# A change to a kernel

A Trainium2 kernel in Tile for eight cores. Each change is traced through the code before it is run; then its result is given, and at the end why.

## The inputs

From the reference program:

~~~python
kernel_name = 'mk_pixart_seq_d2_seqx_r8_ae5c6a'
~~~

The reference program's inputs, by name, type and shape, before any split over the cores:

~~~text
x: bfloat16 [4, 512, 128]
cond_1024: bfloat16 [4, 128]
ctx_1024: bfloat16 [4, 77, 128]
L0_xcond_ln_gamma: bfloat16 [128]
L0_xcond_ln_beta: bfloat16 [128]
L0_xcond_Wq: bfloat16 [128, 128]
L0_xcond_Wk: bfloat16 [128, 128]
L0_xcond_Wv: bfloat16 [128, 128]
L0_xcond_router_W: bfloat16 [384, 3]
L0_xcond_router_b: bfloat16 [3]
L0_xcond_e_w1: bfloat16 [3, 384, 256]
L0_xcond_e_b1: bfloat16 [3, 256]
L0_xcond_e_w2: bfloat16 [3, 256, 128]
L0_xcond_e_b2: bfloat16 [3, 128]
L0_xcond_gate_w1: bfloat16 [384, 128]
L0_xcond_gate_b1: bfloat16 [128]
L0_xcond_gate_w2: bfloat16 [128, 128]
L0_xcond_gate_b2: bfloat16 [128]
L0_xcond_out_w: bfloat16 [128, 128]
L0_xcond_out_b: bfloat16 [128]
L1_xcond_W_mod: bfloat16 [128, 768]
L1_xcond_b_mod: bfloat16 [768]
L1_xcond_W_qkv: bfloat16 [128, 384]
L1_xcond_b_qkv: bfloat16 [384]
L1_xcond_W_proj: bfloat16 [128, 128]
L1_xcond_b_proj: bfloat16 [128]
L1_xcond_W_qc: bfloat16 [128, 128]
L1_xcond_b_qc: bfloat16 [128]
L1_xcond_W_kvc: bfloat16 [128, 256]
L1_xcond_b_kvc: bfloat16 [256]
L1_xcond_W_cproj: bfloat16 [128, 128]
L1_xcond_b_cproj: bfloat16 [128]
L1_xcond_W_mlp1: bfloat16 [128, 512]
L1_xcond_b_mlp1: bfloat16 [512]
L1_xcond_W_mlp2: bfloat16 [512, 128]
L1_xcond_b_mlp2: bfloat16 [128]
~~~

## The kernel

This version passes the check below.

~~~python
import concourse.tile as tile
import concourse.bass as bass
from concourse import mybir
from concourse.libnrt import (
    PhysicalAddress,
    get_dma_mask_from_physical,
    logical_to_physical_core_id,
)
FP = mybir.dt.float32
BF = mybir.dt.bfloat16
A = mybir.ActivationFunctionType
O = mybir.AluOpType
X = mybir.AxisListType.X
XY = mybir.AxisListType.XY
ENG = mybir.EngineType
EPS_HI = 9.98377799987793e-07
EPS_LO = 1e-6 - EPS_HI
_B3 = ("core_a", "core_b")
SET_EXP = "natural_log_exp_and_others"
SET_SILU = "silu_and_others"
SET_GELU = "gelu_apprx_tanh_and_others"
def input_shard_spec():
    return {
        "x": (_B3, "hbm", None),
        "cond_1024": (_B3, None),
        "ctx_1024": (_B3, None, None),
    }
def _phys(arm, r):
    return logical_to_physical_core_id(
        arm.logical - arm.logical % 8 + r, arm.node_id_4, trn_type="TRN2"
    )
def _mask(a, b):
    return get_dma_mask_from_physical(a, b) & 0xFFFF
def kernel(tc, ins, outs):
    nc = tc.nc
    out = outs[0]
    P0 = "L0_xcond_"
    P1 = "L1_xcond_"
    NS = mybir.DependencyInfo(mybir.DependencyClass.NoSync, mybir.DependencyReason.DATA)
    from contextlib import ExitStack
    with ExitStack() as es:
        sb = es.enter_context(tc.sbuf_pool(name="sb", bufs=1))
        def T(name, shape, dt=BF):
            return sb.tile(shape, dt, name=name, tag=name)
        V, S, G, PE = nc.vector, nc.scalar, nc.gpsimd, nc.tensor
        sy = nc.sync
        set_table = S.preload_act_table_set
        act = S.activation
        def mm(o, l, r, start=True, stop=True, chk=False):
            return PE.matmul(o, lhsT=l, rhs=r, start=start, stop=stop, skip_group_check=chk)
        xn_par = T("xn_par", [128, 256])
        gat = T("gat", [128, 8, 2, 128])
        cc = es.enter_context(
            tc.collective(replica_groups=[list(range(8))], shared_outs=[xn_par[:], gat[:]], sems=3)
        )
        def load(eng, name, shape, src):
            t = T(name, shape)
            eng.dma_start(out=t[:], in_=src)
            return t
        def col(name):
            return ins[name].rearrange("(p o) -> p o", o=1)
        def row(name):
            return ins[name].rearrange("(o p) -> o p", o=1)
        x_sb = load(sy, "x_sb", [128, 2, 128], ins["x"][0].rearrange("(p t) f -> p t f", t=2))
        ctx = load(sy, "ctx", [77, 128], ins["ctx_1024"][0])
        gb = T("gb", [128, 2])
        sy.dma_start(out=gb[:, 0:1], in_=col(P0 + "ln_gamma"))
        sy.dma_start(out=gb[:, 1:2], in_=col(P0 + "ln_beta"))
        wk = load(sy, "wk", [128, 128], ins[P0 + "Wk"][:, :])
        wq = load(sy, "wq", [128, 128], ins[P0 + "Wq"][:, :])
        wv = load(sy, "wv", [128, 128], ins[P0 + "Wv"][:, :])
        w1 = [T("w1_%d" % k, [128, 3, 256]) for k in range(3)]
        def load_w1(k):
            sy.dma_start(out=w1[k][:], in_=ins[P0 + "e_w1"][:, k * 128 : k * 128 + 128, :].rearrange("e p r -> p e r"))
        load_w1(1)
        rw = load(sy, "rw", [128, 3, 3], ins[P0 + "router_W"].rearrange("(k p) e -> p k e", p=128))
        load_w1(2)
        load_w1(0)
        gw1 = load(sy, "gw1", [128, 3, 128], ins[P0 + "gate_w1"].rearrange("(k p) f -> p k f", p=128))
        w2 = T("w2", [128, 3, 2, 128])
        sy.dma_start(
            out=w2[:].rearrange("p e k h -> p e (k h)"),
            in_=ins[P0 + "e_w2"].rearrange("e (p k) h -> p e (k h)", k=2),
        )
        wmod = load(sy, "wmod", [128, 768], ins[P1 + "W_mod"][:, :])
        gw2 = load(sy, "gw2", [128, 128], ins[P0 + "gate_w2"][:, :])
        ow = load(sy, "ow", [128, 128], ins[P0 + "out_w"][:, :])
        wqkv = load(sy, "wqkv", [128, 384], ins[P1 + "W_qkv"][:, :])
        wproj = load(sy, "wproj", [128, 128], ins[P1 + "W_proj"][:, :])
        wcp = load(sy, "wcp", [128, 128], ins[P1 + "W_cproj"][:, :])
        wkvc = load(sy, "wkvc", [128, 256], ins[P1 + "W_kvc"][:, :])
        wqc = load(sy, "wqc", [128, 128], ins[P1 + "W_qc"][:, :])
        wm1 = load(sy, "wm1", [128, 512], ins[P1 + "W_mlp1"][:, :])
        wm2 = load(sy, "wm2", [128, 4, 128], ins[P1 + "W_mlp2"].rearrange("(p k) f -> p k f", k=4))
        es.enter_context(tc.manual_schedule(engines={ENG.PE, ENG.Activation, ENG.DVE, ENG.Pool}))
        set_table(SET_EXP)
        ones = T("ones", [128, 256])
        V.memset(ones[:], 1.0)
        ident = T("ident", [128, 128])
        G.affine_select(
            out=ident[:], in_=ones[:, :128], pattern=[[-1, 128]],
            compare_op=O.is_equal, fill=0.0, base=0, channel_multiplier=1,
        )
        eps5 = T("eps5", [128, 1], FP)
        V.memset(eps5[:], 1e-5)
        eps6 = T("eps6", [128, 1], FP)
        V.memset(eps6[:], 1e-6)
        vte = T("vte", [128, 78])
        V.memset(vte[:, 0:1], 0.0)
        cond_e = T("cond_e", [128, 78])
        V.memset(cond_e[:], 0.0)
        br2 = T("br2", [128, 384])
        V.memset(br2[:], 0.0)
        pn = T("pn", [128, 2, 79])
        V.memset(pn[:, :, 0:1], 1.0)
        V.memset(pn[:, :, 78:79], 1.0)
        onesm = T("onesm", [128, 128])
        V.memset(onesm[:], 1.0 / 128.0)
        ebase = T("ebase", [128, 6], FP)
        V.memset(ebase[:], 2.718281828459045)
        e0r = T("e0r", [128, 128])
        V.memset(e0r[:], 0.0)
        V.memset(e0r[0:1, :], 1.0)
        onez = T("onez", [128, 4, 32])
        V.memset(onez[:], 0.0)
        for j in range(4):
            V.memset(onez[:, j, 8 * j : 8 * j + 8], 1.0)
        cnd_b = T("cnd_b", [128, 1])
        G.dma_start(out=cnd_b[:], in_=ins["cond_1024"].rearrange("o p -> p o"))
        vw = T("vw", [79, 899])
        G.dma_start(out=vw[78:79, 768:771], in_=row(P0 + "router_b"))
        G.dma_start(out=vw[78:79, 0:768], in_=ins[P0 + "e_b1"].rearrange("(o e) r -> o (e r)", o=1))
        G.dma_start(out=vw[78:79, 771:899], in_=row(P0 + "gate_b1"))
        G.dma_start(out=br2[0:1, :], in_=ins[P0 + "e_b2"].rearrange("(o e) r -> o (e r)", o=1))
        brow = T("brow", [11, 128])
        brow2 = T("brow2", [6, 128])
        def bias_rows(t, lst):
            pos = 0
            for nm_, k in lst:
                G.dma_start(out=t[pos : pos + k, :], in_=ins[nm_].rearrange("(k p) -> k p", k=k))
                pos += k
        bias_rows(brow, ((P0 + "gate_b2", 1), (P0 + "out_b", 1), (P1 + "b_mod", 6), (P1 + "b_qkv", 3)))
        pp = es.enter_context(tc.psum_pool(name="pp", bufs=1))
        def pre(name, shape, dt=FP):
            return pp.tile(shape, dt, name=name, tag="pre", bufs=1)
        with tc.psum_pool(name="ps1", bufs=1) as ps:
            def cp(name, shape, dt=FP):
                return ps.tile(shape, dt, name=name, tag="c", bufs=2)
            def hp(name, shape, dt=FP):
                return ps.tile(shape, dt, name=name, tag="h", bufs=4)
            dum = ps.tile([128, 512], FP, name="dum", tag="dum", bufs=1)
            def dummyw(n):
                for _ in range(n):
                    mm(dum[:], ones[:, 0:128], ones[:].rearrange("p (o f) -> p o f", o=1).to_broadcast([128, 2, 256]),
                       True, True, True)
            def dum256(n):
                for _ in range(n):
                    mm(dum[:, 0:256], onesm[:], ones[:], True, True, True)
            dummyw(7)
            st = T("st", [128, 2, 6], FP)
            mv = T("mv", [128, 2, 2], FP)
            rs0 = T("rs0", [128, 2], FP)
            xh = T("xh", [128, 2, 128])
            for t in range(2):
                V.bn_stats(st[:, t, :], x_sb[:, t, :])
            for t in range(2):
                V.bn_aggr(mv[:, t, :], st[:, t, :])
            act(rs0[:], mv[:, :, 1], A.Ln, bias=eps5[:, 0:1])
            act(rs0[:], rs0[:], A.Exp, scale=-0.5)
            cst = T("cst", [128, 6], FP)
            cmv = T("cmv", [128, 2], FP)
            crs = T("crs", [128, 1], FP)
            chx = T("chx", [128, 128])
            V.bn_stats(cst[:77], ctx[:])
            V.bn_aggr(cmv[:77], cst[:77])
            epst = T("epst", [128, 256])
            V.memset(epst[:], 0.0)
            V.memset(epst[0:1, :], EPS_HI)
            V.memset(epst[32:33, :], EPS_LO)
            p_ct = pre("p_ct", [128, 77], BF)
            PE.transpose(p_ct[:, :], ctx[:, :], ident[:77, :77])
            ctxT = T("ctxT", [128, 77])
            S.copy(ctxT[:], p_ct[:])
            for t in range(2):
                V.tensor_scalar(
                    xh[:, t, :], x_sb[:, t, :], mv[:, t, 0:1], rs0[:, t : t + 1], O.subtract, O.mult
                )
            p_k = hp("p_k", [128, 77])
            mm(p_k[:], wk[:], ctxT[:])
            p_nx = [cp("p_nx%d" % t, [128, 128], BF) for t in range(2)]
            PE.transpose(p_nx[0][:], xh[:, 0, :], ident[:])
            p_wq = hp("p_wq", [128, 128], BF)
            PE.transpose(p_wq[:], wq[:], ident[:])
            PE.transpose(p_nx[1][:], xh[:, 1, :], ident[:])
            kT0 = T("kT0", [128, 77])
            S.copy(kT0[:], p_k[:])
            wqT = T("wqT", [128, 128])
            S.copy(wqT[:], p_wq[:])
            cv = T("cv", [128, 3], FP)
            V.tensor_copy(cv[:, 0:2], gb[:])
            gam, bet, cnd = cv[:, 0:1], cv[:, 1:2], cv[:, 2:3]
            nxT = T("nxT", [128, 256])
            for t in range(2):
                V.tensor_scalar(nxT[:, t * 128 : t * 128 + 128], p_nx[t][:], gam, bet, O.mult, O.add)
            p_kq = hp("p_kq", [128, 77])
            mm(p_kq[:], wqT[:], kT0[:])
            p_vt = hp("p_vt", [128, 77])
            mm(p_vt[:], wv[:], ctxT[:])
            kq = T("kq", [128, 77])
            S.mul(kq[:], p_kq[:], 128.0 ** -0.5)
            act(crs[:77], cmv[:77, 1:2], A.Ln, bias=eps6[:77, 0:1])
            act(crs[:77], crs[:77], A.Exp, scale=-0.5)
            V.tensor_copy(vte[:, 1:78], p_vt[:])
            cen = T("cen", [128, 128])
            V.tensor_scalar(cen[:], ident[:], -1.0 / 128.0, None, O.add)
            p_sc = cp("p_sc", [128, 2, 128])
            for t in range(2):
                mm(p_sc[:, t, 0:77], nxT[:, t * 128 : t * 128 + 128], kq[:])
            nm = T("nm", [128, 2], FP)
            V.tensor_reduce(nm[:], p_sc[:, :, 0:77], axis=X, op=O.max, negate=True)
            V.tensor_copy(cond_e[:, 0:1], cnd_b[:])
            V.tensor_copy(cv[:, 2:3], cnd_b[:])
            sc = T("sc", [128, 1])
            sct = T("sct", [128, 2], FP)
            V.tensor_scalar(sct[:, 0:1], cnd, -80.0, None, O.max)
            pe_ = T("pe_", [128, 2, 77])
            dn = T("dn", [128, 2], FP)
            rd = T("rd", [128, 2], FP)
            for t in range(2):
                act(pe_[:, t, :], p_sc[:, t, 0:77], A.Exp, bias=nm[:, t : t + 1], accum_out=dn[:, t : t + 1])
            act(sct[:, 1:2], sct[:, 0:1], A.Exp, scale=-1.0)
            pvA = hp("pvA", [128, 512])
            pvB = hp("pvB", [128, 512])
            def vwmm(s_, k, st_):
                mm(pvA[:78, 0:512], s_[:], w1[k][:, 0:2, :].rearrange("p e r -> p (e r)"), st_, not st_, True)
                mm(pvB[:78, 0:256], s_[:], w1[k][:, 2, :], st_, not st_, True)
                mm(pvB[:78, 256:259], s_[:], rw[:, k, :], False, not st_, True)
            vwmm(vte, 1, True)
            vwmm(cond_e, 2, False)
            for t in range(2):
                V.reciprocal(rd[:, t : t + 1], dn[:, t : t + 1])
                V.tensor_scalar(pn[:, t, 1:78], pe_[:, t, :], rd[:, t : t + 1], None, O.mult)
            S.copy(vw[0:78, 512:771], pvB[:78, 0:259])
            set_table(SET_SILU)
            p_pt = cp("p_pt", [128, 256], BF)
            PE.transpose(p_pt[:79, 0:128], pn[:, 0, :], ident[:])
            V.tensor_copy(vw[0:78, 0:512], pvA[:78, :])
            pnT = T("pnT", [79, 256])
            w1v = w1[0][:].rearrange("p e (q two) -> p e two q", two=2)
            vwv = vw[:, 0:768].rearrange("p (e q two) -> p e two q", e=3, two=2)
            hT = {}
            def nx_part(e):
                hT[e] = hp("hT%d" % e, [128, 512])
                for k in range(2 if e < 3 else 1):
                    mm(hT[e][:, k * 256 : k * 256 + 256], w1v[:, e, k, :] if e < 3 else gw1[:, 0, :], nxT[:],
                       k == 0, False, True)
            def pn_part(e):
                for k in range(2 if e < 3 else 1):
                    mm(hT[e][:, k * 256 : k * 256 + 256], vwv[:, e, k, :] if e < 3 else vw[:, 771:899], pnT[:],
                       False, True, True)
            p_lg = cp("p_lg", [128, 2, 4])
            nx_part(2)
            PE.transpose(p_pt[:79, 128:256], pn[:, 1, :], ident[:])
            V.tensor_copy(pnT[:], p_pt[:79, :])
            for t in range(2):
                mm(p_lg[:, t, 0:3], nxT[:, t * 128 : t * 128 + 128], rw[:, 0, :], t == 0, False, True)
            nx_part(0)
            for t in range(2):
                mm(p_lg[:, t, 0:3], pnT[:, t * 128 : t * 128 + 128], vw[:, 768:771], False, True, True)
            pn_part(2)
            pn_part(0)
            pvC = cp("pvC", [128, 128])
            mm(pvC[:78, :], vte[:], gw1[:, 1, :], True, False)
            mm(pvC[:78, :], cond_e[:], gw1[:, 2, :], False, True)
            nx_part(1)
            pn_part(1)
            nx_part(3)
            rm = T("rm", [128, 2, 1], FP)
            V.tensor_reduce(rm[:].rearrange("p a b -> p (a b)"), p_lg[:, :, 0:3], axis=X, op=O.max, negate=True)
            rz = T("rz", [128, 2, 3], FP)
            V.tensor_tensor(rz[:], p_lg[:, :, 0:3], rm[:].to_broadcast([128, 2, 3]), O.add)
            rp = T("rp", [128, 2, 3], FP)
            G.tensor_tensor(rp[:], ebase[:].rearrange("p (a b) -> p a b", a=2), rz[:], O.pow)
            V.tensor_copy(vw[0:78, 771:899], pvC[:78, :])
            pn_part(3)
            V.tensor_scalar(sct[:, 1:2], sct[:, 1:2], 1.0, None, O.add)
            V.reciprocal(sct[:, 0:1], sct[:, 1:2])
            V.tensor_tensor(sc[:], cnd, sct[:, 0:1], O.mult)
            V.tensor_scalar(chx[:77], ctx[:], cmv[:77, 0:1], crs[:77], O.subtract, O.mult)
            p_wp = pre("p_wp", [128, 256], BF)
            PE.transpose(p_wp[:, 0:128], wproj[:], ident[:])
            PE.transpose(p_wp[:, 128:256], wcp[:], ident[:])
            wpT = T("wpT", [128, 2, 128])
            V.tensor_copy(wpT[:].rearrange("p a b -> p (a b)"), p_wp[:])
            p_cn = pre("p_cn", [128, 77], BF)
            PE.transpose(p_cn[:], chx[:77, :], ident[:77, :77])
            cnT = T("cnT", [128, 77])
            V.tensor_copy(cnT[:], p_cn[:])
            mask = T("mask", [128, 4], FP)
            V.tensor_reduce(
                mask[:], ident[:].rearrange("p (i j d) -> p j i d", i=4, j=4), axis=XY, op=O.add
            )
            hS = T("hS", [128, 4, 512])
            for e in (2, 0, 1):
                act(hS[:, e, :], hT[e][:], A.Silu)
            act(hS[:, 3, 0:256], hT[3][:, 0:256], A.Silu)
            oe = [hp("oe%d" % t, [128, 384]) for t in range(2)]
            for t in range(2):
                mm(oe[t][:], e0r[:], br2[:], True, False, True)
            for e in (2, 0, 1):
                for t in range(2):
                    for k in range(2):
                        mm(oe[t][:, e * 128 : e * 128 + 128], hS[:, e, k * 256 + t * 128 : k * 256 + t * 128 + 128],
                           w2[:, e, k, :], False, e == 1 and k == 1, True)
                if e == 2:
                    p_xT = cp("p_xT", [128, 256], BF)
                    for t in range(2):
                        PE.transpose(p_xT[:, t * 128 : t * 128 + 128], x_sb[:, t, :], ident[:])
                    dummyw(1)
                elif e == 0:
                    dummyw(1)
            p_g = hp("p_g", [128, 256])
            mm(p_g[:], gw2[:], hS[:, 3, 0:256])
            p_bc = pre("p_bc", [128, 16], BF)
            PE.transpose(p_bc[:, 0:11], brow[:, :], ident[:11, :11])
            oeS = [T("oeS%d" % t, [128, 384]) for t in range(2)]
            xT = T("xT", [128, 256])
            dg = T("dg", [128, 6, 128])
            def mkdg(t, e):
                V.tensor_scalar(dg[:, t * 3 + e, :], ident[:], rp[:, t, e : e + 1], 0.5, O.mult, O.mult)
            rsum = T("rsum", [128, 2], FP)
            V.tensor_reduce(rsum[:], rp[:], axis=X, op=O.add)
            rr = T("rr", [128, 2], FP)
            mkdg(0, 0)
            V.reciprocal(rr[:], rsum[:])
            for t in range(2):
                act(oeS[t][:], oe[t][:], A.Copy, scale=rr[:, t : t + 1])
            mkdg(0, 1)
            mkdg(0, 2)
            for e in range(3):
                mkdg(1, e)
            V.tensor_copy(xT[:], p_xT[:])
            bc = T("bc", [128, 16], FP)
            V.tensor_copy(bc[:, 0:11], p_bc[:, 0:11])
            hb = T("hb", [128, 2], FP)
            V.tensor_scalar(hb[:], bc[:, 0:2], 0.5, None, O.mult)
            p_mod = pre("p_mod", [128, 8])
            for j in range(6):
                mm(p_mod[:, j : j + 1], wmod[:, j * 128 : j * 128 + 128], sc[:], j == 0, True, True)
            dum256(2)
            p_r = cp("p_r", [128, 256])
            for t in range(2):
                for e in range(3):
                    mm(p_r[:, t * 128 : t * 128 + 128], oeS[t][:, e * 128 : e * 128 + 128],
                       dg[:, t * 3 + e, :], t == 0 and e == 0, e == 2, True)
            tg = T("tg", [128, 256], FP)
            act(tg[:], p_g[:], A.Tanh, scale=0.5, bias=hb[:, 0:1])
            set_table(SET_EXP)
            rS = T("rS", [128, 256])
            V.tensor_copy(rS[:], p_r[:])
            p_xc1 = cp("p_xc1", [128, 256])
            mm(p_xc1[:], cen[:], xT[:], True, False)
            dum256(1)
            p_r2 = hp("p_r2", [128, 256])
            mm(p_r2[:], ow[:], rS[:])
            tg1 = T("tg1", [128, 256], FP)
            V.tensor_scalar(tg1[:], tg[:], 1.0, None, O.add)
            y0 = T("y0", [128, 256])
            V.scalar_tensor_tensor(y0[:], p_r2[:], hb[:, 1:2], tg1[:], O.add, O.mult)
            mm(p_xc1[:], cen[:], y0[:], False, True)
            def ln_feat(name, xc, alloc, fill):
                pv = alloc(name + "_pv", [128, 256])
                mm(pv[:, 0:256], ones[:, 0:128], epst[:], True, False)
                sq = T(name + "_sq", [128, 256])
                S.square(sq[:], xc)
                fill(1)
                mm(pv[:, 0:256], onesm[:], sq[:], False, True)
                fill(4)
                rs = T(name + "_rs", [128, 256], FP)
                act(pv[:, 0:256], pv[:, 0:256], A.Ln)
                act(rs[:], pv[:, 0:256], A.Exp, scale=-0.5)
                xn = T(name + "_xn", [128, 256])
                return xn, rs
            xn1, rs1 = ln_feat("l1", p_xc1[:], cp, dum256)
            mod = T("mod", [128, 6], FP)
            V.tensor_tensor(mod[:], p_mod[:, 0:6], bc[:, 2:8], O.add)
            s1 = T("s1", [128, 2], FP)
            V.tensor_scalar(s1[:, 0:1], mod[:, 1:2], 1.0, None, O.add)
            V.tensor_scalar(s1[:, 1:2], mod[:, 4:5], 1.0, None, O.add)
            modb = T("modb", [128, 6])
            V.tensor_copy(modb[:], mod[:])
            gate_a = mod[:, 2:3]
            ceng = T("ceng", [128, 128])
            V.tensor_scalar(ceng[:], cen[:], gate_a, None, O.mult)
            wqkvm = T("wqkvm", [128, 384])
            V.tensor_scalar(wqkvm[:], wqkv[:], s1[:, 0:1], None, O.mult)
            p_b = pre("p_b", [128, 8])
            mm(p_b[:, 0:1], wqkv[:, 0:128], modb[:, 0:1], True, True, True)
            mm(p_b[:, 1:2], wqkv[:, 256:384], modb[:, 0:1], False, True, True)
            p_wpc = pre("p_wpc", [128, 256])
            mm(p_wpc[:, 0:128], wpT[:, 0, :], ceng[:], True, True, True)
            mm(p_wpc[:, 128:256], wpT[:, 1, :], cen[:], False, True, True)
            dum256(2)
            bcol = T("bcol", [128, 2], FP)
            V.tensor_tensor(bcol[:, 0:1], p_b[:, 0:1], bc[:, 8:9], O.add)
            V.tensor_tensor(bcol[:, 1:2], p_b[:, 1:2], bc[:, 10:11], O.add)
            bqm = T("bqm", [128, 4], FP)
            V.tensor_scalar(bqm[:], mask[:], bcol[:, 0:1], None, O.mult)
            wpC = T("wpC", [128, 2, 128])
            V.tensor_copy(wpC[:].rearrange("p a b -> p (a b)"), p_wpc[:])
            V.tensor_tensor(xn1[:], p_xc1[:], rs1[:], O.mult)
            vz = T("vz", [128, 4, 4, 4, 32])
            vcz = T("vcz", [128, 4, 4, 32])
            for c in range(2):
                G.memset(vz[:, c].rearrange("p b c d -> p (b c d)"), 0.0)
            bias_rows(brow2, ((P1 + "b_qc", 1), (P1 + "b_kvc", 2), (P1 + "b_proj", 1), (P1 + "b_cproj", 1),
                              (P1 + "b_mlp2", 1)))
            bm1 = T("bm1", [1, 512])
            G.dma_start(out=bm1[:], in_=row(P1 + "b_mlp1"))
            for arm in tc.SwitchCoreId([ENG.Pool], n=512):
                me = arm.logical % 8
                pd = _phys(arm, me ^ 1)
                cc.remote_dma(
                    xn_par[:], xn1[:], remote_sem=cc.sems[0], pid=PhysicalAddress.from_phys(pd).pnc,
                    routing_id=arm.pa.rid, dma_engine_mask=_mask(arm.pa.phys, pd),
                )
            for c in range(2, 4):
                G.memset(vz[:, c].rearrange("p b c d -> p (b c d)"), 0.0)
            G.memset(vcz[:].rearrange("p b c d -> p (b c d)"), 0.0)
            cc.wait_inc(cc.sems[0], 16, acquire=[xn_par[:]])
        ps = es.enter_context(tc.psum_pool(name="ps2", bufs=1, reuse_waits="tile"))
        def big(name, shape, dt=FP):
            return ps.tile(shape, dt, name=name, tag="big", bufs=3)
        xb = pre
        def accb(name, shape, dt=FP):
            return ps.tile(shape, dt, name=name, tag="acc", bufs=1)
        def vz_dst(tl, n, off):
            a = tl[:]
            return bass.AP(tensor=a.tensor, offset=a.offset + off,
                           ap=[[a.ap[0][0], n], [128, 4], [40, 4], [1, 8]])
        class Qm:
            def __init__(self, name, bcolv, bm, a, b):
                self.t, self.bcolv, self.bm, self.a, self.b = T(name, [128, 4, 256]), bcolv, bm, a, b
            def dve(self, j):
                V.tensor_scalar(self.t[:, j, :], self.a[:, 0:256], self.bcolv, mask[:, j : j + 1], O.add, O.mult)
            def act(self, j):
                S.activation(self.t[:, j, :], self.b[:, 0:256], A.Identity, scale=mask[:, j : j + 1],
                             bias=self.bm[:, j : j + 1])
        kT = [T("kT%d" % c, [128, 128]) for c in range(4)]
        def k_out(c, src):
            V.tensor_copy(kT[c][:], src)
        def v_out(c, src):
            V.tensor_copy(vz_dst(vz, 128, c * 512), src.rearrange("p (i j d) -> p i j d", i=4, j=4))
        pk0 = big("pk0", [128, 256])
        pqa = big("pqa", [128, 256])
        pqb = accb("pqb", [128, 256])
        pv0 = xb("pv0", [128, 256])
        qm = Qm("qm", bcol[:, 0:1], bqm, pqa, pqb)
        mm(pk0[:], wqkvm[:, 128:256], xn1[:])
        mm(pqa[:], wqkvm[:, 0:128], xn1[:])
        mm(pqb[:], wqkvm[:, 0:128], xn1[:])
        for c in range(2):
            mm(pv0[:, c * 128 : c * 128 + 128], xn1[:, c * 128 : c * 128 + 128], wqkvm[:, 256:384],
               c == 0, True, True)
        S.copy(kT[0][:], pk0[:, 0:128])
        qm.dve(0)
        qm.act(1)
        qm.dve(2)
        qm.dve(3)
        for c in range(2):
            v_out(c, pv0[:, c * 128 : c * 128 + 128])
        k_out(1, pk0[:, 128:256])
        class Attn:
            def __init__(self, name, q, kt, chunks, vsel, nk):
                self.name, self.q, self.kt, self.vsel, self.nk = name, q, kt, vsel, nk
                self.units = [(c, jp) for c in chunks for jp in range(2)]
                self.nu = len(self.units)
                self.p, self.first = {}, set()
            def S(self, u):
                c, jp = self.units[u]
                nk = self.nk
                st = [big("%s_s%d%d" % (self.name, u, h), [128, 2, 512]) for h in range(2)]
                for i in (2, 3, 0, 1):
                    mm(st[i // 2][:nk, i % 2, :], self.kt[c][32 * i : 32 * i + 32, 0:nk],
                       self.q[32 * i : 32 * i + 32, 2 * jp : 2 * jp + 2, :].rearrange("p a b -> p (a b)"))
                for h in range(2):
                    p_ = sb.tile([128, 2, 2, 256], BF, name=self.name + "p", tag="prob", bufs=5)
                    if u == self.nu - 1 and h == 1:
                        for jj in range(2):
                            act(p_[:nk, :, jj, :], st[h][:nk, :, jj * 256 : jj * 256 + 256], A.Exp, scale=8.0 ** -0.5)
                    else:
                        act(p_[:nk].rearrange("p a b c -> p (a b c)"),
                            st[h][:nk].rearrange("p a b -> p (a b)"), A.Exp, scale=8.0 ** -0.5)
                    for i in (2 * h, 2 * h + 1):
                        for jj in range(2):
                            self.p[u, i, jj] = p_[:nk, i % 2, jj, :]
            def PV(self, u):
                c, jp = self.units[u]
                last = u == self.nu - 1
                for g in ((0, 1), (2, 3)) if last else ((0, 1, 2, 3),):
                    for jj in range(2):
                        j = jp * 2 + jj
                        for w in range(2):
                            for i in g:
                                l = self.vsel(c, i, j) if w == 0 else onez[: self.nk, j, :]
                                st_ = i not in self.first
                                self.first.add(i)
                                mm(self.acc[32 * i : 32 * i + 32, w * 256 : w * 256 + 256], l,
                                   self.p[u, i, jj], st_, last and jj == 1 and w == 1, True)
            def run(self, hooks=()):
                hooks = list(hooks)
                self.S(0)
                self.acc = accb(self.name + "acc", [128, 512])
                for u in range(self.nu):
                    if u + 1 < self.nu:
                        self.S(u + 1)
                    if hooks:
                        hooks.pop(0)()
                    self.PV(u)
                return self.acc
        def normalize(name, acc):
            r = T(name + "_rd", [128, 256], FP)
            act(acc[:, 256:512], acc[:, 256:512], A.Ln)
            act(r[:], acc[:, 256:512], A.Exp, scale=-1.0)
            o = T(name + "_o", [128, 256])
            V.tensor_tensor(o[:], acc[:, 0:256], r[:], O.mult)
            return o
        L = {}
        def h_par():
            pkv = xb("pkv", [128, 512])
            mm(pkv[:, 0:256], wqkvm[:, 128:256], xn_par[:], True, True, True)
            for c in range(2):
                mm(pkv[:, 256 + c * 128 : 384 + c * 128], xn_par[:, c * 128 : c * 128 + 128], wqkvm[:, 256:384],
                   False, True, True)
            for k in range(2):
                k_out(2 + k, pkv[:, k * 128 : k * 128 + 128])
            for k in range(2):
                v_out(2 + k, pkv[:, 256 + k * 128 : 384 + k * 128])
        def h_bias():
            p_bc2 = pre("p_bc2", [128, 8], BF)
            PE.transpose(p_bc2[:, 0:6], brow2[:, :], ident[:6, :6])
            L["bd"] = bd = T("bd", [128, 8], FP)
            V.tensor_copy(bd[:, 0:6], p_bc2[:, 0:6])
            bcolb = T("bcolb", [128, 2])
            V.tensor_copy(bcolb[:, 0:1], bcol[:, 1:2])
            V.tensor_copy(bcolb[:, 1:2], bd[:, 2:3])
            p_b2 = pre("p_b2", [128, 8])
            mm(p_b2[:, 0:1], wproj[:], bcolb[:, 0:1], True, True, True)
            mm(p_b2[:, 1:2], wcp[:], bcolb[:, 1:2], False, True, True)
            L["bqcm"] = bqcm = T("bqcm", [128, 4], FP)
            V.tensor_scalar(bqcm[:], mask[:], bd[:, 0:1], None, O.mult)
            L["bc2"] = bc2 = T("bc2", [128, 3], FP)
            V.tensor_tensor(bc2[:, 0:2], p_b2[:, 0:2], bd[:, 3:5], O.add)
            V.tensor_tensor(bc2[:, 0:1], bc2[:, 0:1], gate_a, O.mult)
            V.tensor_tensor(bc2[:, 2:3], mod[:, 5:6], bd[:, 5:6], O.mult)
            L["x1p"] = x1p = T("x1p", [128, 256])
            V.scalar_tensor_tensor(x1p[:], y0[:], bc2[:, 0:1], xT[:], O.add, O.add)
            L["x1pp"] = x1pp = T("x1pp", [128, 256])
            V.tensor_scalar(x1pp[:], x1p[:], bc2[:, 1:2], None, O.add)
        def h_cross2():
            p_kc = pre("p_kc", [128, 208])
            mm(p_kc[:, 0:77], wkvc[:, 0:128], cnT[:], True, True, True)
            mm(p_kc[:77, 80:208], cnT[:], wkvc[:, 128:256], False, True, True)
            L["kcT"] = kcT = T("kcT", [128, 77])
            V.tensor_copy(kcT[:], p_kc[:, 0:77])
            V.tensor_copy(vz_dst(vcz, 77, 0), p_kc[:77, 80:208].rearrange("p (i j d) -> p i j d", i=4, j=4))
        def h_mlp():
            L["wm1m"] = wm1m = T("wm1m", [128, 512])
            V.tensor_scalar(wm1m[:], wm1[:], s1[:, 1:2], None, O.mult)
            p_br = pre("p_br", [128, 512])
            mm(p_br[0:1, :], modb[:, 3:4], wm1[:], True, False)
            mm(p_br[0:1, :], ones[0:1, 0:1], bm1[:], False, True)
            L["b1r"] = b1r = T("b1r", [1, 512])
            V.tensor_copy(b1r[:], p_br[0:1, :])
        def h_mlp2():
            gmd = T("gmd", [128, 128])
            V.tensor_scalar(gmd[:], ident[:], mod[:, 5:6], None, O.mult)
            p_gm = pre("p_gm", [128, 128])
            mm(p_gm[:], ones[:, 0:128], gmd[:])
            gm = T("gm", [128, 1, 128])
            V.tensor_copy(gm[:, 0, :], p_gm[:])
            L["w2g"] = w2g = T("w2g", [128, 4, 128])
            V.tensor_tensor(w2g[:], wm2[:], gm[:].to_broadcast([128, 4, 128]), O.mult)
            L["p_xc2"] = p_xc2 = xb("p_xc2", [128, 256])
            mm(p_xc2[:], cen[:], L["x1p"][:], True, False)
        sa = Attn("sa", qm.t, kT, [0, 1, 2, 3], lambda c, i, j: vz[:, c, i, j, :], 128)
        acc = sa.run([h_par, h_bias, h_mlp, h_cross2, h_mlp2])
        x1p, x1pp, kcT, wm1m, b1r, w2g, bd, bc2 = (
            L[k] for k in ("x1p", "x1pp", "kcT", "wm1m", "b1r", "w2g", "bd", "bc2"))
        D = {}
        def fill2(n):
            for _ in range(n):
                mm(D["t"][:, 0:256], onesm[:], ones[:], True, True, True)
        D["t"] = big("dum2", [128, 512])
        fill2(4)
        oT = normalize("sa", acc)
        p_xc2 = L["p_xc2"]
        mm(p_xc2[:], wpC[:, 0, :], oT[:], False, True)
        xn2, rs2 = ln_feat("l2", p_xc2[:], big, fill2)
        V.tensor_tensor(xn2[:], p_xc2[:], rs2[:], O.mult)
        q2 = Qm("qm2", bd[:, 0:1], L["bqcm"], big("pq2a", [128, 256]), big("pq2b", [128, 256]))
        mm(q2.a[:], wqc[:], xn2[:])
        mm(q2.b[:], wqc[:], xn2[:])
        p_pj = accb("p_pj", [128, 256])
        mm(p_pj[:], wproj[:], oT[:])
        q2.act(1)
        q2.dve(0)
        q2.dve(2)
        q2.dve(3)
        x2 = T("x2", [128, 256])
        V.scalar_tensor_tensor(x2[:], p_pj[:], gate_a, x1pp[:], O.mult, O.add)
        ca = Attn("ca", q2.t, [kcT], [0], lambda c, i, j: vcz[:77, i, j, :], 77)
        p_xc3 = xb("p_xc3", [128, 256])
        def h_x2():
            mm(p_xc3[:], cen[:], x2[:], True, False)
        D["t"] = accb("dum4", [128, 512])
        fill2(4)
        acc2 = ca.run([h_x2])
        D["t"] = big("dum3", [128, 512])
        fill2(4)
        o2T = normalize("ca", acc2)
        mm(p_xc3[:], wpC[:, 1, :], o2T[:], False, True)
        xn3, rs3 = ln_feat("l3", p_xc3[:], big, fill2)
        set_table(SET_GELU)
        V.tensor_tensor(xn3[:], p_xc3[:], rs3[:], O.mult)
        p_cj = big("p_cj", [128, 256])
        mm(p_cj[:], wcp[:], o2T[:])
        x3 = T("x3", [128, 256])
        V.scalar_tensor_tensor(x3[:], p_cj[:], bc2[:, 2:3], x2[:], O.add, O.add)
        hm = [big("hm%d" % t, [128, 4, 128]) for t in range(2)]
        wm1v = wm1m[:].rearrange("p (q k) -> p k q", k=4)
        b1v = b1r[:].rearrange("p (q k) -> p k q", k=4)
        p_y = [big("p_y0", [128, 128]), accb("p_y1", [128, 128])]
        for t in range(2):
            for k in range(4):
                mm(hm[t][:, k, :], b1v[:, k, :], ones[0:1, 0:128], k == 0, False, True)
        for t in range(2):
            for k in range(4):
                mm(hm[t][:, k, :], wm1v[:, k, :], xn3[:, t * 128 : t * 128 + 128], False, True, True)
        for t in range(2):
            mm(p_y[t][:], x3[:, t * 128 : t * 128 + 128], ident[:], True, False)
        yo = T("yo", [128, 2, 128])
        for t in range(2):
            hg = T("hg%d" % t, [128, 4, 128])
            act(hg[:].rearrange("p a b -> p (a b)"), hm[t][:].rearrange("p a b -> p (a b)"), A.Gelu_apprx_tanh)
            for k in range(4):
                mm(p_y[t][:], hg[:, k, :], w2g[:, k, :], False, k == 3)
            V.tensor_copy(yo[:, t, :], p_y[t][:])
        ov = out.rearrange("b (h p t) f -> p (b h) t f", h=2, t=2)
        for arm in tc.SwitchCoreId([ENG.Pool, ENG.SP, ENG.Activation], n=512):
            me = arm.logical % 8
            pd = _phys(arm, 0)
            if me:
                cc.remote_dma(
                    gat[:, me], yo[:], remote_sem=cc.sems[1 if me < 4 else 2],
                    pid=PhysicalAddress.from_phys(pd).pnc,
                    routing_id=arm.pa.rid, dma_engine_mask=_mask(arm.pa.phys, pd),
                )
            else:
                def tot(rs):
                    return sum(bin(_mask(_phys(arm, r), pd)).count("1") for r in rs)
                nc.sync.dma_start(out=ov[:, 0], in_=yo[:])
                cc.wait_inc(cc.sems[1], tot(range(1, 4)), acquire=[gat[:, 1:4]])
                nc.sync.dma_start(out=ov[:, 1:4], in_=gat[:, 1:4])
                cc.wait_inc(cc.sems[2], tot(range(4, 8)), acquire=[gat[:, 4:8]])
                nc.scalar.dma_start(out=ov[:, 4:8], in_=gat[:, 4:8])
~~~

## The check

Each version is built for the chip and then run in the instruction-level simulator with its race detector on. The run must end, and the outputs must be finite and agree with the reference within bounds. A version can fail by a data race, a semaphore race, a deadlock, NaN or inf, wrong values, a read of memory that it has not written, or a refusal by the build. The simulator fills memory that was never written with NaN and refuses most reads of bytes that still belong to an earlier tile. Tile gives a tile its slot at its first write; tiles of one tag take their slots in the order in which the code first writes them, while other ready work may be reordered; a deadlock over slots is found when the kernel is built. The race detector takes semaphore waits and drains, with what follows from them, as order. Queue order serves between TensorE's matmuls and transposes, except in the row-tile case below; on another engine it does not order a compute instruction's write after an earlier compute instruction's read, whatever the distance. It also counts as data races, when nothing orders them, two engines on one PSUM bank and 32-partition quadrant, reads included; two matmuls from different row tiles of one tiling mode into one bank and quadrant; and two Pool instructions in which different Q7 cores both read or both write the same 16 partitions, the cores being counted from each operand's start partition. A wait on an engine's compute instruction covers its earlier compute instructions. Most reads of SBUF or PSUM bytes last written under another tensor's name are refused, padding included.

## Change 1, to the kernel above

~~~diff
--- before.py
+++ after.py
@@ -173,7 +173,7 @@
             chx = T("chx", [128, 128])
             V.bn_stats(cst[:77], ctx[:])
             V.bn_aggr(cmv[:77], cst[:77])
-            epst = T("epst", [128, 256])
+            epst = T("epst", [128, 1])
             V.memset(epst[:], 0.0)
             V.memset(epst[0:1, :], EPS_HI)
             V.memset(epst[32:33, :], EPS_LO)
@@ -244,7 +244,7 @@
             set_table(SET_SILU)
             p_pt = cp("p_pt", [128, 256], BF)
             PE.transpose(p_pt[:79, 0:128], pn[:, 0, :], ident[:])
-            V.tensor_copy(vw[0:78, 0:512], pvA[:78, :])
+            V.tensor_copy(vw[0:78, 0:256], pvA[:78, 0:256])
             pnT = T("pnT", [79, 256])
             w1v = w1[0][:].rearrange("p e (q two) -> p e two q", two=2)
             vwv = vw[:, 0:768].rearrange("p (e q two) -> p e two q", e=3, two=2)
@@ -262,6 +262,7 @@
             nx_part(2)
             PE.transpose(p_pt[:79, 128:256], pn[:, 1, :], ident[:])
             V.tensor_copy(pnT[:], p_pt[:79, :])
+            V.tensor_copy(vw[0:78, 256:512], pvA[:78, 256:512])
             for t in range(2):
                 mm(p_lg[:, t, 0:3], nxT[:, t * 128 : t * 128 + 128], rw[:, 0, :], t == 0, False, True)
             nx_part(0)
@@ -292,14 +293,6 @@
             PE.transpose(p_wp[:, 128:256], wcp[:], ident[:])
             wpT = T("wpT", [128, 2, 128])
             V.tensor_copy(wpT[:].rearrange("p a b -> p (a b)"), p_wp[:])
-            p_cn = pre("p_cn", [128, 77], BF)
-            PE.transpose(p_cn[:], chx[:77, :], ident[:77, :77])
-            cnT = T("cnT", [128, 77])
-            V.tensor_copy(cnT[:], p_cn[:])
-            mask = T("mask", [128, 4], FP)
-            V.tensor_reduce(
-                mask[:], ident[:].rearrange("p (i j d) -> p j i d", i=4, j=4), axis=XY, op=O.add
-            )
             hS = T("hS", [128, 4, 512])
             for e in (2, 0, 1):
                 act(hS[:, e, :], hT[e][:], A.Silu)
@@ -316,9 +309,10 @@
                     p_xT = cp("p_xT", [128, 256], BF)
                     for t in range(2):
                         PE.transpose(p_xT[:, t * 128 : t * 128 + 128], x_sb[:, t, :], ident[:])
-                    dummyw(1)
-                elif e == 0:
-                    dummyw(1)
+                    p_cn = pre("p_cn", [128, 77], BF)
+                    PE.transpose(p_cn[:], chx[:77, :], ident[:77, :77])
+                    cnT = T("cnT", [128, 77])
+                    V.tensor_copy(cnT[:], p_cn[:])
             p_g = hp("p_g", [128, 256])
             mm(p_g[:], gw2[:], hS[:, 3, 0:256])
             p_bc = pre("p_bc", [128, 16], BF)
@@ -347,7 +341,22 @@
             p_mod = pre("p_mod", [128, 8])
             for j in range(6):
                 mm(p_mod[:, j : j + 1], wmod[:, j * 128 : j * 128 + 128], sc[:], j == 0, True, True)
-            dum256(2)
+            mod = T("mod", [128, 6], FP)
+            V.tensor_tensor(mod[:], p_mod[:, 0:6], bc[:, 2:8], O.add)
+            s1 = T("s1", [128, 2], FP)
+            V.tensor_scalar(s1[:, 0:1], mod[:, 1:2], 1.0, None, O.add)
+            V.tensor_scalar(s1[:, 1:2], mod[:, 4:5], 1.0, None, O.add)
+            modb = T("modb", [128, 6])
+            V.tensor_copy(modb[:], mod[:])
+            gate_a = mod[:, 2:3]
+            ceng = T("ceng", [128, 128])
+            V.tensor_scalar(ceng[:], cen[:], gate_a, None, O.mult)
+            wqkvm = T("wqkvm", [128, 384])
+            V.tensor_scalar(wqkvm[:], wqkv[:], s1[:, 0:1], None, O.mult)
+            mask = T("mask", [128, 4], FP)
+            V.tensor_reduce(
+                mask[:], ident[:].rearrange("p (i j d) -> p j i d", i=4, j=4), axis=XY, op=O.add
+            )
             p_r = cp("p_r", [128, 256])
             for t in range(2):
                 for e in range(3):
@@ -363,14 +372,22 @@
             dum256(1)
             p_r2 = hp("p_r2", [128, 256])
             mm(p_r2[:], ow[:], rS[:])
+            p_b = pre("p_b", [128, 8])
+            mm(p_b[:, 0:1], wqkv[:, 0:128], modb[:, 0:1], True, True, True)
+            mm(p_b[:, 1:2], wqkv[:, 256:384], modb[:, 0:1], False, True, True)
             tg1 = T("tg1", [128, 256], FP)
             V.tensor_scalar(tg1[:], tg[:], 1.0, None, O.add)
             y0 = T("y0", [128, 256])
             V.scalar_tensor_tensor(y0[:], p_r2[:], hb[:, 1:2], tg1[:], O.add, O.mult)
+            bcol = T("bcol", [128, 2], FP)
+            V.tensor_tensor(bcol[:, 0:1], p_b[:, 0:1], bc[:, 8:9], O.add)
+            V.tensor_tensor(bcol[:, 1:2], p_b[:, 1:2], bc[:, 10:11], O.add)
+            bqm = T("bqm", [128, 4], FP)
+            V.tensor_scalar(bqm[:], mask[:], bcol[:, 0:1], None, O.mult)
             mm(p_xc1[:], cen[:], y0[:], False, True)
             def ln_feat(name, xc, alloc, fill):
                 pv = alloc(name + "_pv", [128, 256])
-                mm(pv[:, 0:256], ones[:, 0:128], epst[:], True, False)
+                mm(pv[:, 0:256], ones[:, 0:128], epst[:].to_broadcast([128, 256]), True, False)
                 sq = T(name + "_sq", [128, 256])
                 S.square(sq[:], xc)
                 fill(1)
@@ -382,33 +399,13 @@
                 xn = T(name + "_xn", [128, 256])
                 return xn, rs
             xn1, rs1 = ln_feat("l1", p_xc1[:], cp, dum256)
-            mod = T("mod", [128, 6], FP)
-            V.tensor_tensor(mod[:], p_mod[:, 0:6], bc[:, 2:8], O.add)
-            s1 = T("s1", [128, 2], FP)
-            V.tensor_scalar(s1[:, 0:1], mod[:, 1:2], 1.0, None, O.add)
-            V.tensor_scalar(s1[:, 1:2], mod[:, 4:5], 1.0, None, O.add)
-            modb = T("modb", [128, 6])
-            V.tensor_copy(modb[:], mod[:])
-            gate_a = mod[:, 2:3]
-            ceng = T("ceng", [128, 128])
-            V.tensor_scalar(ceng[:], cen[:], gate_a, None, O.mult)
-            wqkvm = T("wqkvm", [128, 384])
-            V.tensor_scalar(wqkvm[:], wqkv[:], s1[:, 0:1], None, O.mult)
-            p_b = pre("p_b", [128, 8])
-            mm(p_b[:, 0:1], wqkv[:, 0:128], modb[:, 0:1], True, True, True)
-            mm(p_b[:, 1:2], wqkv[:, 256:384], modb[:, 0:1], False, True, True)
-            p_wpc = pre("p_wpc", [128, 256])
+            p_wpc = hp("p_wpc", [128, 256])
             mm(p_wpc[:, 0:128], wpT[:, 0, :], ceng[:], True, True, True)
             mm(p_wpc[:, 128:256], wpT[:, 1, :], cen[:], False, True, True)
             dum256(2)
-            bcol = T("bcol", [128, 2], FP)
-            V.tensor_tensor(bcol[:, 0:1], p_b[:, 0:1], bc[:, 8:9], O.add)
-            V.tensor_tensor(bcol[:, 1:2], p_b[:, 1:2], bc[:, 10:11], O.add)
-            bqm = T("bqm", [128, 4], FP)
-            V.tensor_scalar(bqm[:], mask[:], bcol[:, 0:1], None, O.mult)
+            V.tensor_tensor(xn1[:], p_xc1[:], rs1[:], O.mult)
             wpC = T("wpC", [128, 2, 128])
             V.tensor_copy(wpC[:].rearrange("p a b -> p (a b)"), p_wpc[:])
-            V.tensor_tensor(xn1[:], p_xc1[:], rs1[:], O.mult)
             vz = T("vz", [128, 4, 4, 4, 32])
             vcz = T("vcz", [128, 4, 4, 32])
             for c in range(2):
@@ -465,11 +462,11 @@
         S.copy(kT[0][:], pk0[:, 0:128])
         qm.dve(0)
         qm.act(1)
+        k_out(1, pk0[:, 128:256])
         qm.dve(2)
         qm.dve(3)
         for c in range(2):
             v_out(c, pv0[:, c * 128 : c * 128 + 128])
-        k_out(1, pk0[:, 128:256])
         class Attn:
             def __init__(self, name, q, kt, chunks, vsel, nk):
                 self.name, self.q, self.kt, self.vsel, self.nk = name, q, kt, vsel, nk
@@ -564,14 +561,6 @@
             L["kcT"] = kcT = T("kcT", [128, 77])
             V.tensor_copy(kcT[:], p_kc[:, 0:77])
             V.tensor_copy(vz_dst(vcz, 77, 0), p_kc[:77, 80:208].rearrange("p (i j d) -> p i j d", i=4, j=4))
-        def h_mlp():
-            L["wm1m"] = wm1m = T("wm1m", [128, 512])
-            V.tensor_scalar(wm1m[:], wm1[:], s1[:, 1:2], None, O.mult)
-            p_br = pre("p_br", [128, 512])
-            mm(p_br[0:1, :], modb[:, 3:4], wm1[:], True, False)
-            mm(p_br[0:1, :], ones[0:1, 0:1], bm1[:], False, True)
-            L["b1r"] = b1r = T("b1r", [1, 512])
-            V.tensor_copy(b1r[:], p_br[0:1, :])
         def h_mlp2():
             gmd = T("gmd", [128, 128])
             V.tensor_scalar(gmd[:], ident[:], mod[:, 5:6], None, O.mult)
@@ -584,9 +573,9 @@
             L["p_xc2"] = p_xc2 = xb("p_xc2", [128, 256])
             mm(p_xc2[:], cen[:], L["x1p"][:], True, False)
         sa = Attn("sa", qm.t, kT, [0, 1, 2, 3], lambda c, i, j: vz[:, c, i, j, :], 128)
-        acc = sa.run([h_par, h_bias, h_mlp, h_cross2, h_mlp2])
-        x1p, x1pp, kcT, wm1m, b1r, w2g, bd, bc2 = (
-            L[k] for k in ("x1p", "x1pp", "kcT", "wm1m", "b1r", "w2g", "bd", "bc2"))
+        acc = sa.run([h_par, h_bias, h_cross2, h_mlp2])
+        x1p, x1pp, kcT, w2g, bd, bc2 = (
+            L[k] for k in ("x1p", "x1pp", "kcT", "w2g", "bd", "bc2"))
         D = {}
         def fill2(n):
             for _ in range(n):
@@ -597,11 +586,19 @@
         p_xc2 = L["p_xc2"]
         mm(p_xc2[:], wpC[:, 0, :], oT[:], False, True)
         xn2, rs2 = ln_feat("l2", p_xc2[:], big, fill2)
+        wm1m = T("wm1m", [128, 512])
+        V.tensor_scalar(wm1m[:], wm1[:], s1[:, 1:2], None, O.mult)
+        p_br = big("p_br", [128, 512])
+        mm(p_br[0:1, :], modb[:, 3:4], wm1[:], True, False)
+        mm(p_br[0:1, :], ones[0:1, 0:1], bm1[:], False, True)
+        b1r = T("b1r", [1, 512])
+        V.tensor_copy(b1r[:], p_br[0:1, :])
         V.tensor_tensor(xn2[:], p_xc2[:], rs2[:], O.mult)
-        q2 = Qm("qm2", bd[:, 0:1], L["bqcm"], big("pq2a", [128, 256]), big("pq2b", [128, 256]))
+        q2 = Qm("qm2", bd[:, 0:1], L["bqcm"], accb("pq2a", [128, 256]), big("pq2b", [128, 256]))
         mm(q2.a[:], wqc[:], xn2[:])
         mm(q2.b[:], wqc[:], xn2[:])
-        p_pj = accb("p_pj", [128, 256])
+        fill2(3)
+        p_pj = big("p_pj", [128, 256])
         mm(p_pj[:], wproj[:], oT[:])
         q2.act(1)
         q2.dve(0)
@@ -613,8 +610,6 @@
         p_xc3 = xb("p_xc3", [128, 256])
         def h_x2():
             mm(p_xc3[:], cen[:], x2[:], True, False)
-        D["t"] = accb("dum4", [128, 512])
-        fill2(4)
         acc2 = ca.run([h_x2])
         D["t"] = big("dum3", [128, 512])
         fill2(4)
~~~

### Trace

1. Hunks in order.
 - `epst` shrinks to `[128, 1]`.
 - The copy of `pvA` (tag h) into `vw` is split: columns 0:256 at the old place, 256:512 after the `pnT` copy.
 - `p_cn`/`cnT` (tag pre) move into the `e == 2` arm; `mask` moves later; both `dummyw(1)` calls go.
 - `mod`, `s1`, `modb`, `ceng`, `wqkvm` and `mask` move up behind `p_mod`, and `dum256(2)` there goes.
 - `p_b` moves behind `p_r2`, and `bcol`/`bqm` behind `y0`.
 - `ln_feat` broadcasts `epst`. `p_wpc` goes from tag pre to tag h. `xn1` is written before `wpC`.
 - `k_out(1)` moves up between `qm.act(1)` and `qm.dve(2)`.
 - `h_mlp` is removed; its body stands after `ln_feat("l2")`, with `p_br` in tag big.
 - `pq2a` moves to acc, `p_pj` to big; `fill2(3)` on `dum2` is added; `dum4` goes.

2. `epst`. The three memsets write partitions 0..127, then 0 and 32, of a one-column tile, so no byte stays unwritten. `epst[:].to_broadcast([128, 256])` gives 256 moving columns with step 0. The product per output is EPS_HI + EPS_LO, as with 256 real columns. Is a zero innermost step legal for a moving operand? An operand is a start and step/count pairs, and the Trainium skill's SBUF page puts the partitions in dim 0, which still steps one row here. No width rule is touched: N is 256 and the dtype bf16. `dummyw` already streams a zero step, though in the middle dimension. The values agree, with a little doubt left on the builder.

3. The `vw` split. `vwv[:, e]` covers columns 256e to 256e+255. `pn_part(2)` reads 512:768, from `S.copy(vw[0:78, 512:771], ...)`. `pn_part(0)` reads 0:256, from the first half. `pn_part(1)` reads 256:512, written by the second half, which stands in the code before `pn_part(1)`. Row 78 comes from the Pool DMAs. All columns are therefore written first.

4. Does the split stall tag h? First writes run p_k, p_wq, p_kq, p_vt, pvA, pvB, hT2, hT0, hT1, hT3. hT1 is the first that may need `pvA`'s slot. The second half waits on VectorE behind `pnT`, which waits for `PE.transpose(p_pt[:79, 128:256], ...)`. That transpose is issued after `nx_part(2)` and before `nx_part(0)`, ahead of hT1 on the PE. hT2 and hT0 have the slots of p_kq and p_vt, both read earlier. No cycle forms.

5. Tag pre, one slot: p_ct, p_wp, p_cn, p_bc, p_mod, p_b, then pv0. p_cn's transpose waits for the `wpT` copy, which precedes it on VectorE. `cnT`'s copy waits for the PE to pass the `e == 2` matmuls, which need `hS[:, 2]` and `br2`; nothing there needs a later VectorE result, and `chx` is written above. p_xT in tag c needs p_lg's or pvC's slot; `rz` and the `vw[0:78, 771:899]` copy are earlier on VectorE. p_bc then waits for `cnT`. The chain runs forward.

6. p_mod waits for the `bc` copy, whose VectorE predecessors are `mkdg`, `rr` and `xT`; these need `rp` and p_xT, all issued before p_mod. VectorE then does `mod`, which reads `p_mod[:, 0:6]` and `bc[:, 2:8]`, both written. The PE's next work, p_r, needs `oeS` and `dg`, already queued before. `rS` follows `mask`; `p_r2` needs `rS`.

7. p_b needs p_mod's slot, free once `mod` has read it, and `modb`, written before `rS`. `bcol` reads p_b on VectorE after `y0`, which needs p_r2 and `tg1`; p_b stands between p_r2 and the second `p_xc1` matmul, so the PE reaches it without `y0`. `bqm` reads `mask`, now written earlier. Every moved reader stands below its writer: `ceng` before p_wpc, `gate_a` before `h_bias`, `s1` before `wm1m`.

8. p_wpc in tag h. Behind p_g and p_r2 come the slots of oe0 and oe1, read by the `oeS` activations before p_r. Its `wpC` copy stands inside the `with` block, after `xn1`. `xn1` waits on `rs1` and ScalarE, which depends on the PE's squares and fills, not on `wpC`. The ps2 pool waits per tile for whatever ps1 tile held a bank. Two matmuls share its bank, the first with start and the second without, on disjoint columns: the second finds clear bits and overwrites.

9. `k_out(1)` moved. ScalarE reads `pk0[:, 0:128]` by `S.copy`, VectorE reads `pk0[:, 128:256]`: one bank, same quadrants, now closer in time. Is there order? The Trainium skill's PSUM page counts read against read as a collision, so order is required. Tile serialises any same-bank pair of two engines within a tensor, and `S.copy` is traced first, so VectorE's copy waits for it. `qm.dve` reads pqa and `qm.act` pqb, separate tiles. The bank is kept by that dependency.

10. `h_mlp` removed. The hook list has four entries for eight units. `h_bias` sets `x1p` in trip 1, used by `h_mlp2` in trip 3; `L` no longer needs wm1m or b1r, which are now plain names read by `wm1v` and `b1v`. `bm1` is loaded by the Pool DMA. On VectorE `wm1m`, then `b1r` (waits for p_br), then `xn2`; p_br needs only `modb`, `wm1`, `ones` and `bm1`. The K=1 matmul follows a full-K one in the same bank, a different tiling mode and the same group. This closes.

11. Tag big, three slots of two banks; with acc and pre that makes eight banks. After `sa`: dum2, l2_pv, p_br fill all three. pq2b is the fourth first write, and `fill2(3)` writes `D["t"]`, still dum2, after `mm(q2.b[:], ...)`. Could pq2b wait for dum2? If slots rotated strictly, yes: the PE would block on pq2b before the last use of dum2, a deadlock. But slots come from a free pool. At pq2b, l2_pv's last accessor, `act(rs[:], ...)`, and p_br's, the `b1r` copy, are both earlier in code, so two slots are or become free without dum2. Neither depends on pq2b. dum2 may stay live.

12. p_pj next: it takes the other freed slot or dum2's after `fill2(3)`. Then ca's two score tiles: among p_pj, pq2b and the third slot, pq2b is freed by `q2.act(1)` ahead of the exps on ScalarE, and p_pj by `x2` after `q2.dve(3)`. None waits on the scores. ca has two units, so S(1) waits on S(0)'s exps only.

13. acc: sa's accumulator is read by `normalize`, whose `oT` precedes pq2a. pq2a is read by `q2.dve`; then ca's accumulator follows. With dum4 gone no one else claims the slot. The first PV matmul per i has start set on its own quadrant, and the w == 1 half finds clear bits. p_xc3 follows p_xc2 in pre, read by `xn2` before `h_x2`. VectorE reads pq2a, ScalarE pq2b, in separate banks.

14. Weighing: no race, unwritten read or changed value is found. The riskiest new access is `fill2(3)` on dum2 with pq2b allocated before it, closed by `act(rs[:], pv[:, 0:256], A.Exp, scale=-0.5)` and `V.tensor_copy(b1r[:], p_br[0:1, :])`, which free other slots first. Should that fail, it would be a deadlock at build; second, a refusal of the zero-step operand. The forecast is a pass.

Verdict before the run: it passes the check (chance of passing: 77 in 100).

### Result

The version passed the check.

## Why change 1 passed

A near version deadlocked:

~~~text
concourse.bass_interp.DeadlockException: Deadlock detected!
Tile pv0_1002 (needed by I-1007, InstMatmult from kernel.py::50) is waiting for a slot of tag 'pre' of pool 'pp' (bufs=1); all of that tag's slots are held by p_wpc_457.
If the tiles on a line above must be live at the same time, raise bufs= for their tag or give some of them another tag.
Core 0, ins I-1008, InstMatmult from kernel.py::50 deadlocked waiting for instruction I-1007, InstMatmult from kernel.py::50 to start in instruction I-1008
Core 0, ins I-1015, InstTensorCopy from kernel.py::448 deadlocked waiting for instruction I-1008, InstMatmult from kernel.py::50 to complete in instruction I-1015
[cut]
~~~

From that version to this one:

~~~diff
--- before.py
+++ after.py
@@ -400,9 +400,11 @@
                 return xn, rs
             xn1, rs1 = ln_feat("l1", p_xc1[:], cp, dum256)
-            p_wpc = pre("p_wpc", [128, 256])
+            p_wpc = hp("p_wpc", [128, 256])
             mm(p_wpc[:, 0:128], wpT[:, 0, :], ceng[:], True, True, True)
             mm(p_wpc[:, 128:256], wpT[:, 1, :], cen[:], False, True, True)
             dum256(2)
             V.tensor_tensor(xn1[:], p_xc1[:], rs1[:], O.mult)
+            wpC = T("wpC", [128, 2, 128])
+            V.tensor_copy(wpC[:].rearrange("p a b -> p (a b)"), p_wpc[:])
             vz = T("vz", [128, 4, 4, 4, 32])
             vcz = T("vcz", [128, 4, 4, 32])
@@ -466,6 +468,4 @@
         for c in range(2):
             v_out(c, pv0[:, c * 128 : c * 128 + 128])
-        wpC = T("wpC", [128, 2, 128])
-        V.tensor_copy(wpC[:].rearrange("p a b -> p (a b)"), p_wpc[:])
         class Attn:
             def __init__(self, name, q, kt, chunks, vsel, nk):
~~~

The place that could most easily have broken is the one-slot tag `pre`. `xb = pre`, so `pv0` takes that slot.

In the near version `p_wpc` was also `pre`, and its only reader, the `wpC` copy, stood after `v_out(c, pv0[...])` on VectorE. The message says `pv0_1002`, needed by I-1007, waits for the slot held by `p_wpc_457`. I-1008, also a matmul, waits behind I-1007. I-1015, a TensorCopy, waits for I-1008. Counted in the code it is the first `v_out`: the six instructions between are `S.copy`, three `qm.dve`, `qm.act(1)` and `k_out(1)`. The `wpC` copy is queued behind it on VectorE, so `p_wpc` is never released and the cycle closes.

Here `V.tensor_copy(wpC[:].rearrange("p a b -> p (a b)"), p_wpc[:])` stands right after `xn1`, ahead of every reader of `pv0`, and `p_wpc = hp(...)` takes it off `pre`. The last `pre` tile before `pv0` is then `p_b`, released by the two `bcol` adds before `xn1`.

The kernel before the change kept `p_wpc` in `pre` and passed, because its copy preceded `xn1`; so the copy's place alone protects. Tag `h` with the late copy is not run.

The deciding rule, from the message and the code: a tile's last reader must not queue behind an instruction that needs the next tile of its slot.

On a chip. No chip run of this version is shown, and a pass in the simulator leaves that open.

The trace in hindsight. The forecast was right. Step 8 decided it: the `wpC` copy stands in the `with` block and `p_wpc` uses tag `h`; step 5 lists `pv0` straight after `p_b`.

Step 12 is false in "S(1) waits on S(0)'s exps only": `big` has three slots and each unit takes two, so one of S(1)'s tiles takes the slot left over by `dum2`, `pq2b` or `p_pj`; only the other needs an S(0) exp.

Step 13 is false in "no one else claims the slot": `accb("p_y1", [128, 128])` takes it after `ca`'s accumulator.

Two slips change nothing in the forecast. Step 1 lists `mask` among the lines that move up, but it moves down, as the same step says first. Step 8 speaks of "the PE's squares", but `S.square` runs on ScalarE and the PE only sums its result.

Step 11 rested on the free pool not rotating strictly; the pass settles that, and step 2's doubt over the zero-step operand at the build.

To carry over. When a PSUM tile's reader moves later on its queue, check that no instruction ahead of it there needs the next tile of the same single-slot tag.
